# A change to a kernel

A Trainium2 kernel in raw Bass. Each change is traced through the code before it is run; then its result is given, and at the end why.

## The inputs

From the reference program:

~~~python
kernel_name = 'mk_adaln_d1_jaxref_r4_3e8f2e'
~~~

The reference program's inputs, by name, type and shape:

~~~text
L0_attn_x: float32 [4, 512, 512]
L0_attn_Wxproj: float32 [257, 512]
L0_attn_Winproj: float32 [128, 512]
L0_attn_Woutproj: float32 [512, 128]
L0_attn_conv_w: float32 [512, 1, 4]
L0_attn_conv_b: float32 [512]
L0_attn_A_log: float32 [128]
L0_attn_D: float32 [512]
L0_ffn_w_router: float32 [2, 512]
L0_ffn_w_fc: float32 [2, 2048, 512]
L0_ffn_w_proj: float32 [2, 512, 2048]
L0_c: float32 [4, 512]
L0_wmod: float32 [512, 3072]
~~~

## The kernel

This version passes the check below. Parts that the changes do not touch are left out, as marked.

~~~python
import concourse.bass as bass
from concourse import mybir
import numpy as np
from contextlib import ExitStack
F32 = mybir.dt.float32
F32R = mybir.dt.float32r
I32 = mybir.dt.int32
U32 = mybir.dt.uint32
ALU = mybir.AluOpType
ACT = mybir.ActivationFunctionType
P = 128
NB = 4
L = 512
DM = 512
S = 128
TAPS = 4
PAD = TAPS - 1
HID = 2048
NE = 2
TOK = NB * L
KT = DM // P
TJ = L // P
UNITS = (4, 4, 4, 3, 2)
NU = len(UNITS)
FIRST = (0, 4, 8, 12, 15)
NSUB = sum(UNITS)
WIDE = max(UNITS)
ROWS = NSUB * P
HB = 256
NHB = HID // HB
HM = HB // P
CH = 8
META = 4
XRING = 3
EPS = 1e-5
NO_TOKEN = 2 * TOK - 1
class Steps:
    def __init__(self, eng, sem):
        self.eng, self.sem, self.n = eng, sem, 0
    def mark(self, ins):
        ins.then_inc(self.sem, 1)
        self.n += 1
        return self.n
    def settle(self):
        self.eng.wait_ge(self.sem, self.n)
    def link(self, ins):
        self.mark(ins)
        self.settle()
def wait(eng, sem, count):
    if isinstance(count, int) and count <= 0:
        return
    eng.wait_ge(sem, count)
def build(nc, x, cT, wmod, wx, win, wout, conv_w, conv_b, A_log, Dvec, w_router, wffn, out):
    with ExitStack() as ctx:
        base = (nc.sbuf_base + 63) // 64 * 64
        def at(name, shape, dt, offset):
            return nc.alloc_sbuf_tensor_at(name, shape, dt, offset=base + offset)
        def sem(name):
            return ctx.enter_context(nc.semaphore(name))
        def psum(name):
            return ctx.enter_context(nc.psum_tensor(name, [P, 512], F32))
        CHB = CH * 512 * 4
        o_raw, o_whi = 0, CHB
        o_wlo = o_whi + 2 * CHB
        o_xs = o_wlo + 2 * CHB
        XSB = KT * ROWS * 4
        o_acc = o_xs + 2 * XSB
        AB = HM * WIDE * P * 4
        o_a = o_acc + NSUB * DM * 4
        o_const = o_a + 3 * AB
        raw = at("raw", [P, CH, 512], F32, o_raw)
        Whi = at("Whi", [P, 2, CH, 512], F32R, o_whi)
        Wlo = at("Wlo", [P, 2, CH, 512], F32R, o_wlo)
        XSfull = at("XSfull", [P, KT, ROWS], F32, o_xs)
        XSlo = at("XSlo", [P, KT, ROWS], F32R, o_xs)
        XShi = at("XShi", [P, KT, ROWS], F32R, o_xs + XSB)
        acc = at("acc", [P, NSUB, DM], F32, o_acc)
        ahi = at("ahi", [P, HM, WIDE * P], F32R, o_a)
        a_full = at("a_full", [P, HM, WIDE * P], F32, o_a + AB)
        alo = at("alo", [P, HM, WIDE * P], F32R, o_a + AB)
        twice_h = at("twice_h", [P, HM, WIDE * P], F32, o_a + 2 * AB)
        EARLY = CHB // (DM * 4)
        gb_row = [at(f"gb_row{n}", [P, DM], F32, (o_raw if n < 2 * EARLY else o_wlo - 2 * CHB) + n * DM * 4) for n in range(NSUB)]
        ZB = TJ * DM * 4
        res = at("res", [P, 2, TJ, DM], F32, o_whi + CHB)
        z = [at(f"z{b}", [P, TJ, DM], F32, o) for b, o in enumerate((o_wlo + CHB, o_wlo + CHB + ZB, o_raw, o_raw + ZB))]
        bc = at("bc", [P, NB, DM], F32, o_wlo + CHB)
        z2 = at("z2", [P, TJ, DM], F32, o_wlo + CHB + ZB)
        cur = [o_xs + XSB]
        limit = [o_const]
        def take(name, shape, dt=F32):
            o = cur[0]
            cur[0] += (int(np.prod(shape[1:])) * 4 + 31) // 32 * 32
            assert cur[0] <= limit[0], (name, cur[0] - limit[0])
            return at(name, shape, dt, o)
        x_in = take("x_in", [P, XRING, TJ, DM])
        eabs = take("eabs", [P, L])
        Bu = junk = eabs
# ... lines 99 to 102 left out
        hs = take("hs", [P, L])
        hT = [take("hT0", [P, KT, L + PAD]), at("hT1", [P, KT, L + PAD], F32, o_wlo)]
        xc = take("xc", [P, 2, KT, L])
        diag = take("diag", [P, 2, KT, P])
        wx_sb = take("wx_sb", [P, KT, 2 * S + 1])
        win_sb = take("win_sb", [P, KT, S])
        woutg = [take(f"woutg{b}", [P, DM]) for b in range(NB)]
        perm = take("perm", [P, TJ, P])
        rowT = take("rowT", [KT * NB, 3, P])
        ga_bc = at("ga_bc", [P, NB, DM], F32, o_xs)
        wm = [at(f"wm{n}", [P, KT, 512], F32, o) for n, o in enumerate((o_raw, o_raw + ZB, o_whi, o_whi + ZB, o_xs + ZB, o_xs + 2 * ZB))]
        cur[0], limit[0] = o_const, 229368 - base
        const = take
        wout_sb = const("wout_sb", [P, DM])
        ident = const("ident", [P, P])
        before = const("before", [P, P])
# ... lines 119 to 166 left out
        run = const("run", [P, 1])
        posI = const("posI", [P, 2, TJ], I32)
        offI = const("offI", [P, 2, TJ], I32)
        tokbat = const("tokbat", [P, NB * TJ, 2], I32)
        tokF = const("tokF", [P, NB * TJ])
        back = const("back", [P, NB * TJ])
        blkF = const("blkF", [P, NB * TJ])
        pback = const("pback", [P, 1])
        n0f = const("n0f", [P, 1])
        n0I = const("n0I", [P, 1], I32)
        gapI = const("gapI", [P, 1], I32)
        begun = const("begun", [P, NB * TJ])
        over = const("over", [P, 3])
        total = const("total", [P, 2])
        rest = const("rest", [P, 2])
        front = const("front", [P, NU + 1])
        width = const("width", [P, NU])
        reach = const("reach", [P, NU])
        behind = const("behind", [P, NU])
        taken = const("taken", [P, NU])
        ends = const("ends", [P, NU])
        startf = const("startf", [P, NU])
        startI = const("startI", [P, NU], I32)
        pickI = const("pickI", [P, NU + 1], I32)
        meta = const("meta", [P, 2, TJ, META])
        sorted_meta = const("sorted_meta", [P, NSUB, META])
        bank = [psum(f"bank{i}") for i in range(8)]
        pT = bank[0:2]
        pB, pC, pD, pX = bank[2:6]
        pO = bank[6:8]
        hP = (bank[0:2], bank[2:4])
        yP = bank[4:8]
        ga_dram = nc.dram_tensor("ga_rows", [NB, DM], F32, kind="Internal").ap()
        gb_dram = nc.dram_tensor("gb_rows", [NB, DM], F32, kind="Internal").ap()
        wd_dram = nc.dram_tensor("router_rows", [NB, DM], F32, kind="Internal").ap()
        meta_dram = nc.dram_tensor("sorted_rows", [ROWS, META], F32, kind="Internal").ap()
        s_c = sem("c_landed")
        s_wm = [sem(f"wmod_landed{i}") for i in range(6)]
        s_small = sem("small_landed")
        s_wt = sem("mixer_weights_landed")
        s_wr = sem("router_landed")
        s_gbc = sem("ga_broadcast_landed")
        s_bc = sem("router_rows_landed")
        s_md = sem("mod_stored")
        s_x = [sem(f"x_landed{b}") for b in range(NB)]
        s_raw = [sem("raw_fc_landed"), sem("raw_proj_landed")]
        s_mt = sem("sorted_meta_landed")
        s_x2o = [sem(f"residuals_stored{b}") for b in range(NB)]
        s_sc2 = [sem(f"meta_scattered{i}") for i in range(2)]
        SC2_TOTAL = (16 * (NB // 2 * TJ + 1), 16 * NB // 2 * TJ)
        s_gr = [sem(f"gb_row_landed{n}") for n in range(NSUB)]
        s_out = sem("out_scattered")
        s_pass = sem("waits_passed")
        s_const = sem("pool_consts")
        s_dconst = sem("dve_consts")
        s_sil = sem("silu_exp_done")
        s_silu = sem("silu_ready")
        s_cols = sem("mod_columns_ready")
        s_mm = sem("mod_row_done")
        s_wdb = sem("delta_weights_ready")
        s_Dga = sem("D_ga_ready")
        s_diag = sem("diagonals_ready")
        s_wg = sem("out_weights_ready")
        s_ga = sem("ga_ready")
        s_gb = sem("gb_ready")
        s_wd = sem("router_columns_ready")
        s_sm = sem("router_sums_done")
# ... lines 234 to 295 left out
        s_au = sem("a_used_first_half")
        s_yy = sem("y_done")
        s_yu = sem("y_used")
        s_or = sem("out_row_ready")
        NBLK = NB * TJ
        FROM_BACK = ROWS - P
        out_bank = (pO[0], pO[1], pX, pB)
        ORDER = (1, 2, 3, 0)
# ... lines 304 to 308 left out
        def _(sp):
            def load_wmod(n, row):
                sp.dma_start(wm[n][:, :, :], wmod[row]).then_inc(s_wm[n], 16)
            def load_x(b):
                wait(sp, s_x2, TJ * (b - XRING + 1))
                sp.dma_start(x_in[:, b % XRING], x[b]).then_inc(s_x[b], 16)
# ... lines 315 to 329 left out
            def store_rows(dram, n):
                sp.wait_ge(s_row, n + 1)
                for k in range(KT):
                    sp.dma_start(dram[:, P * k:P * k + P], rowT[NB * k:NB * k + NB, n, :]).then_inc(s_md, 16)
# ... lines 334 to 343 left out
            def store_residuals(b):
                sp.wait_ge(s_x2, TJ * (b + 1))
                sp.dma_start(out[L * b:L * b + L].rearrange("(j p) d -> p j d", p=P), res[:, b % 2]).then_inc(s_x2o[b], 16)
            def load_raw(hb, i):
                sp.dma_start(raw[:, 4 * i:4 * i + 4], wffn[hb, :, 4 * i:4 * i + 4]).then_inc(s_raw[i], 16)
# ... lines 349 to 363 left out
            sp.wait_ge(s_unit, 2)
            start_row = [sp.value_load(startI[0:1, u:u + 1], min_val=0, max_val=ROWS - P * UNITS[u]) for u in range(NU)]
            for i in range(2):
                sp.wait_ge(s_sc2[i], SC2_TOTAL[i])
            for u in range(NU):
                sp.dma_start(sorted_meta[:, FIRST[u]:FIRST[u] + UNITS[u], :],
                             meta_dram[bass.ds(start_row[u], P * UNITS[u]), :].rearrange("(s p) c -> p s c", p=P)).then_inc(s_mt, 16)
            with sp.Fori(2, NHB) as hb:
                for i in range(2):
                    sp.wait_ge(s_whi, CH * (hb - 1) + 4 * i + 4)
# ... lines 374 to 376 left out
        def _(pool):
            pool.memset(ident[:, :], 0.0).then_inc(s_const, 1)
            pool.memset(before[:, :], 1.0).then_inc(s_const, 1)
            pool.iota(tokbat[:, :, 0], pattern=[[P, NB * TJ]], base=0, channel_multiplier=1).then_inc(s_const, 1)
            pool.iota(tokbat[:, :, 1], pattern=[[1, NB], [0, TJ]], base=0, channel_multiplier=0).then_inc(s_const, 1)
            pool.memset(gap[:, :], 0.0).then_inc(s_const, 1)
            pool.iota(colidx[:, :].bitcast(I32), pattern=[[1, P]], base=0, channel_multiplier=0).then_inc(s_const, 1)
            pool.wait_ge(s_const, 6)
            pool.affine_select(out=ident[:, :], in_=ident[:, :], compare_op=ALU.not_equal, fill=1.0, base=0,
                               pattern=[[-1, P]], channel_multiplier=1).then_inc(s_const, 1)
            pool.affine_select(out=before[:, :], in_=before[:, :], compare_op=ALU.is_gt, fill=0.0, base=0,
                               pattern=[[1, P]], channel_multiplier=-1).then_inc(s_const, 1)
            pool.iota(gap[:, 1:2].bitcast(I32), pattern=[[0, 1]], base=NO_TOKEN,
                      channel_multiplier=0).then_inc(s_const, 1)
            pool.memset(meta[:, :, :, :], 0.0).then_inc(s_pad, 1)
            for u in range(NU):
                left = NSUB - FIRST[u] - UNITS[u]
                pool.memset(width[:, u:u + 1], float(UNITS[u])).then_inc(s_vec, 1)
                pool.memset(reach[:, u:u + 1], float(UNITS[u] + left)).then_inc(s_vec, 1)
                pool.memset(behind[:, u:u + 1], float(P * left)).then_inc(s_vec, 1)
            pool.wait_ge(s_const, 9)
            pool.wait_ge(s_pad, 1)
            def low(hb, c):
                pool.wait_ge(s_whi, CH * hb + c + 1)
                pool.tensor_tensor(Wlo[:, hb % 2, c, :], raw[:, c, :], Whi[:, hb % 2, c, :].bitcast(F32),
                                   ALU.subtract).then_inc(s_wlo, 1)
            for b in range(NB):
                wait(pool, s_sc2[b % 2], 16 * TJ * (b // 2))
                pool.tensor_copy(meta[:, b % 2, :, 1:3].bitcast(I32), tokbat[:, TJ * b:TJ * b + TJ, :]).then_inc(s_tid, 1)
                pool.wait_ge(s_pos, b + 1)
                pool.wait_ge(s_tw, b + 1)
                pool.wait_ge(s_tid, b + 1)
                for j in range(TJ):
                    pool.indirect_dma_start(out=meta_dram, out_offset=bass.IndirectOffsetOnAxis(ap=posI[:, b % 2, j:j + 1], axis=0),
                                            in_=meta[:, b % 2, j, :], in_offset=None).then_inc(s_sc2[b % 2], 16)
            pool.wait_ge(s_n0, 1)
            pool.indirect_dma_start(out=meta_dram, out_offset=bass.IndirectOffsetOnAxis(ap=gapI[:, 0:1], axis=0),
                                    in_=gap[:, :], in_offset=None).then_inc(s_sc2[0], 16)
            with pool.Fori(1, NHB) as hb:
                with pool.Fori(0, CH) as c:
                    low(hb, c)
            def gather_gb(n):
                pool.indirect_dma_start(out=gb_row[n][:, :], out_offset=None, in_=gb_dram,
                                        in_offset=bass.IndirectOffsetOnAxis(
                                            ap=sorted_meta[:, n, 2:3].bitcast(I32), axis=0)).then_inc(s_gr[n], 16)
            pool.wait_ge(s_md, 192)
            pool.wait_ge(s_mt, 16 * NU)
            pool.wait_ge(s_whi, CH * NHB)
            pool.wait_ge(s_wlo, CH * NHB)
            for b in range(NB):
                pool.wait_ge(s_x2o[b], 16)
            def gather_on(unit, rows):
                pool.wait_ge(s_h[0], unit + 1)
                for n in rows:
                    gather_gb(n)
            def add_rows(u):
                for n in range(FIRST[u], FIRST[u] + UNITS[u]):
                    pool.wait_ge(s_or, n + 1)
                    pool.indirect_dma_start(out=out, out_offset=bass.IndirectOffsetOnAxis(ap=sorted_meta[:, n, 1:2].bitcast(I32), axis=0),
                                            in_=acc[:, n, :], in_offset=None, bounds_check=TOK - 1, oob_is_err=False,
                                            compute_op=ALU.add).then_inc(s_out, 16)
            last = NU * (NHB - 1)
            gather_on(last - 2, range(0, 4))
            gather_on(last - 1, range(4, EARLY))
            pool.wait_ge(s_yy, NSUB * (NHB - 1))
            gather_on(last, range(EARLY, EARLY + 3))
            gather_on(last + 1, range(EARLY + 3, EARLY + 6))
            add_rows(0)
            gather_on(last + 2, range(EARLY + 6, NSUB))
            for u in range(1, NU):
                add_rows(u)
            pool.wait_ge(s_out, 16 * NSUB)
        @block.scalar
        def _(act):
            def guess1(b):
                act.wait_ge(s_zz, b + 1)
                act.activation(lnv[:, :], ve[:, :], ACT.Ln).then_inc(s_l0, 1)
                act.wait_ge(s_l0, b + 1)
                act.activation(r0[:, :], lnv[:, :], ACT.Exp, scale=-0.5).then_inc(s_r0, 1)
            def normalize1(b):
                act.wait_ge(s_rs, b + 1)
                if b >= 2:
                    act.wait_ge(s_mm, b - 1)
                for j in range(TJ):
                    act.activation(z[b][:, j, :], x_in[:, b % XRING, j, :], ACT.Identity, bias=nm[:, j:j + 1],
                                   scale=rs[:, j:j + 1]).then_inc(s_z, 1)
            def modulate1(b):
                wait(act, s_cv, KT * (b - 1))
                wait(act, s_pb, 2 * (b - 1))
                for k in range(KT):
                    act.wait_ge(s_zT, KT * b + k + 1)
                    act.activation(hT[b % 2][:, k, PAD:PAD + L], pT[k % 2][:, :], ACT.Identity,
                                   bias=cols[:, 0, k, b:b + 1], scale=cols[:, 1, k, b:b + 1]).then_inc(s_hT, 1)
            def last_tap(b):
                wait(act, s_y, TJ * (b - 1))
                for k in range(KT):
                    act.wait_ge(s_hT, KT * b + k + 1)
                    act.activation(xc[:, b % 2, k, :], hT[b % 2][:, k, PAD:PAD + L], ACT.Identity,
                                   bias=cb[:, k:k + 1], scale=cw[:, k, PAD:TAPS]).then_inc(s_y0, 1)
            def exp_minus_abs(b):
                act.wait_ge(s_pd, b + 1)
                wait(act, s_hm, b)
                wait(act, s_q, TJ * (b - 1))
                act.activation(eabs[:, :], pD[:, :], ACT.Abs).then_inc(s_ab, 1)
                act.wait_ge(s_ab, b + 1)
                act.activation(eabs[:, :], eabs[:, :], ACT.Exp, scale=-1.0).then_inc(s_u, 1)
            def log_part(b):
                act.wait_ge(s_w1, 2 * b + 2)
                act.activation(lw[:, :], w1[:, :], ACT.Ln).then_inc(s_lw, 1)
            def decay(b):
                act.wait_ge(s_dl, b + 1)
                act.activation(dA[:, :], delta[:, :], ACT.Exp, scale=Acol[:, 0:1]).then_inc(s_dA, 1)
            def guess2(b):
                act.wait_ge(s_ve2, b + 1)
                act.activation(lnv2[:, :], ve2[:, :], ACT.Ln).then_inc(s_l2, 1)
                act.wait_ge(s_l2, b + 1)
                act.activation(r02[:, :], lnv2[:, :], ACT.Exp, scale=-0.5).then_inc(s_r2, 1)
            def normalize2(b):
                act.wait_ge(s_rs2, b + 1)
                if b == 0:
                    act.wait_ge(s_zT, KT * 2)
                wait(act, s_pz, TJ * b)
                for j in range(TJ):
                    act.activation(z2[:, j, :], res[:, b % 2, j, :], ACT.Identity, bias=nm2[:, j:j + 1],
                                   scale=rs2[:, j:j + 1]).then_inc(s_z2, 1)
            def margin_exp(b):
                act.wait_ge(s_al, b + 1)
                act.activation(eal[:, :], al[:, :], ACT.Exp, scale=-1.0).then_inc(s_ea, 1)
            def diagonals(b):
                wait(act, s_y, TJ * (b - 1))
                for k in range(KT):
                    act.activation(diag[:, b % 2, k, :], ident[:, :], ACT.Identity, scale=Dga[:, k, b:b + 1]).then_inc(s_diag, 1)
            def split(hb, c):
                act.activation(Whi[:, hb % 2, c, :], raw[:, c, :], ACT.Copy).then_inc(s_whi, 1)
            def place(b):
# ... lines 512 to 517 left out
                for j in range(TJ):
# ... lines 519 to 523 left out
                    for k in range(KT):
                        act.activation(XSfull[:, k, bass.ds(first[j], P)], place_bank[b][j][:, P * k:P * k + P], ACT.Identity,
                                       bias=cols[:, 4, k, b:b + 1], scale=cols[:, 3, k, b:b + 1]).then_inc(s_e0, 1)
                    if b < NB - 1:
                        act.wait_ge(s_e0, KT * (n + 1))
                        act.activation(XSfull[:, :, bass.ds(first[j] + (FROM_BACK - P * n), P)],
                                       XSfull[:, :, bass.ds(first[j], P)], ACT.Copy).then_inc(s_e1, 1)
            act.preload_act_table_set("natural_log_exp_and_others")
            act.wait_ge(s_c, 16)
# ... lines 533 to 582 left out
            def high_rows(u):
                for k in range(KT):
                    act.activation(XShi[:, k, bass.ds(start_row[u], P * UNITS[u])], XSfull[:, k, bass.ds(start_row[u], P * UNITS[u])],
                                   ACT.Copy).then_inc(s_xhi, 1)
            def job(par, hb, u, between=()):
# ... lines 588 to 594 left out
                for m in range(HM):
# ... lines 596 to 598 left out
                    else:
                        wait(act, s_yy, NSUB * hb + FIRST[u])
                    act.activation(ahi[:, m, 0:w], twice_h[:, m, 0:w], ACT.Square, scale=0.5).then_inc(s_ah[m], 1)
                    act.activation(a_full[:, m, 0:w], twice_h[:, m, 0:w], ACT.Square, scale=0.5).then_inc(s_af[m], 1)
            def split_half(par, hb, i):
                act.wait_ge(s_raw[i], 16 * (hb + 1))
                for c in range(4 * i, 4 * i + 4):
                    act.activation(Whi[:, 1 - par, c, :], raw[:, c, :], ACT.Copy).then_inc(s_whi, 1)
# ... lines 607 to 615 left out
            def block_of_units(par, hb):
                job(par, hb, 0)
                act.wait_ge(s_yy, NSUB * hb)
                for u in range(1, NU):
                    job(par, hb, u)
                    if u in (1, 2):
                        split_half(par, hb + 1, u - 1)
# ... lines 623 to 627 left out
        def _(pe):
            def mod_columns(r):
                pe.wait_ge(s_wm[r], 16)
                if r in (2, 3):
                    pe.wait_ge(s_cols, r if r == 3 else 1)
                for m in range(KT):
                    for k in range(KT):
                        o = KT * NB * (r + 1) + NB * m
                        mm = pe.matmul(mod_bank[r][:, o:o + NB], wm[r][:, k, P * m:P * m + P], sc[:, NB * k:NB * k + NB],
                                       start=(k == 0), stop=(k == KT - 1))
                mm.then_inc(s_mm, 1)
            def turn_columns(n, src):
                o = P * (n + 1)
                pe.transpose(turn_bank[n][0:KT * NB, o:o + P], src.rearrange("p k b -> p (k b)"), ident[:, :]).then_inc(s_tr, 1)
            def router_sums():
                pe.wait_ge(s_cols, 5)
                for n in range(2):
                    pe.wait_ge(s_wd, KT * (n + 1))
                    for k in range(KT):
                        o = KT * NB * 7 + NB * n
                        mm = pe.matmul(pO[0][:, o:o + NB], ones[:, :], wdcol[:, n, k, :], start=(k == 0), stop=(k == KT - 1))
                    mm.then_inc(s_sm, 1)
            def transposes1(b):
                for k in range(KT):
                    if k < 2:
                        wait(pe, s_e0, KT * TJ * (b - 2))
                    wait(pe, s_hT, KT * b + k - 1)
                    for j in range(TJ):
                        if k == 0:
                            pe.wait_ge(s_z, TJ * b + j + 1)
                        mm = pe.transpose(pT[k % 2][:, P * j:P * j + P], z[b][:, j, P * k:P * k + P], ident[:, :])
                    mm.then_inc(s_zT, 1)
            def delta_product(b):
                wait(pe, s_dl, b)
                for k in range(KT):
                    pe.wait_ge(s_hT, KT * b + k + 1)
                    mm = pe.matmul(pD[:, :], wdb[:, k, :], hT[b % 2][:, k, PAD:PAD + L], start=(k == 0), stop=(k == KT - 1))
                mm.then_inc(s_pd, 1)
            def C_product(b):
                wait(pe, s_hm, b)
                for k in range(KT):
                    mm = pe.matmul(pC[:, :], wx_sb[:, k, S:2 * S], hT[b % 2][:, k, PAD:PAD + L],
                                   start=(k == 0), stop=(k == KT - 1))
                mm.then_inc(s_pb, 1)
            def B_product(b):
                wait(pe, s_x2, TJ * b)
                for k in range(KT):
                    mm = pe.matmul(pB[:, :], wx_sb[:, k, 0:S], hT[b % 2][:, k, PAD:PAD + L],
                                   start=(k == 0), stop=(k == KT - 1))
                mm.then_inc(s_pb, 1)
            def state_product(b):
                for k in range(KT):
                    pe.wait_ge(s_cv, KT * b + k + 1)
                    mm = pe.matmul(pX[:, :], win_sb[:, k, :], xc[:, b % 2, k, :], start=(k == 0), stop=(k == KT - 1))
                mm.then_inc(s_px, 1)
# ... lines 683 to 699 left out
            def state_output(b, j):
                pe.matmul(out_bank[j][:, :], hs[:, P * j:P * j + P], woutg[b][:, :], start=False, stop=True).then_inc(s_y, 1)
            def prefix(b):
                pe.wait_ge(s_m1, b + 1)
                pe.wait_ge(s_x2, TJ * (b + 1))
                pe.matmul(pO[0][:, 0:TJ], before[:, :], m1[:, :], start=True, stop=True).then_inc(s_pf, 1)
                pe.matmul(pO[0][:, TJ:2 * TJ], ones[:, :], m1[:, :], start=True, stop=True).then_inc(s_pf, 1)
            def permuted_block(b, j):
                n = TJ * b + j
                if j < 2:
                    pe.wait_ge(s_hT, KT * min(b + 3, NB))
                if b < NB - 1 or j < 2:
                    wait(pe, s_e0, KT * (n - 1))
                pe.wait_ge(s_pm, n + 1)
                pe.wait_ge(s_z2, n + 1)
                for k in range(KT):
                    mm = pe.transpose(place_bank[b][j][:, P * k:P * k + P], z2[:, j, P * k:P * k + P], perm[:, j, :])
                mm.then_inc(s_pz, 1)
# ... lines 718 to 777 left out
            PARTS = ((0, 0), (0, 1), (1, 0))
            W, XS, A = (Whi, Wlo), (XShi, XSlo), (ahi, alo)
            def fc(par, hb, u, landing=False):
                i, w = NU * hb + u, P * UNITS[u]
                def body(pieces):
# ... lines 783 to 808 left out
            def proj(par, hb, u):
                i = NU * hb + u
                def body(experts):
                    for m in range(HM):
                        for s in range(UNITS[u]):
                            for n, (ap, wp) in enumerate(PARTS):
                                mm = pe.matmul(yP[s][:, :], A[ap][:, m, P * s:P * s + P], W[wp][:, par, 4 + 2 * experts[s] + m, :],
                                               start=(m == 0 and n == 0), stop=(m == HM - 1 and n == 2))
                            if m == HM - 1:
                                mm.then_inc(s_yy, 1)
                        if m < HM - 1:
                            mm.then_inc(s_au, 1)
                wait(pe, s_yu, NSUB * hb + FIRST[u])
                for m in range(HM):
                    pe.wait_ge(s_al2[m], i + 1)
# ... lines 824 to 833 left out
            def fc_weights_ready(hb):
                pe.wait_ge(s_whi, CH * hb + CH // 2)
                pe.wait_ge(s_wlo, CH * hb + CH // 2)
            def proj_weights_ready(hb):
                pe.wait_ge(s_whi, CH * (hb + 1))
                pe.wait_ge(s_wlo, CH * (hb + 1))
            def rest_of_block(par, hb, last=False):
                fc(par, hb, 1)
                proj_weights_ready(hb)
                proj(par, hb, 0)
                for u in range(2, NU):
                    fc(par, hb, u)
                    proj(par, hb, u - 1)
                if not last:
                    fc_weights_ready(hb + 1)
                    fc(1 - par, hb + 1, 0)
                proj(par, hb, NU - 1)
# ... lines 851 to 870 left out
        def _(dve):
            own = Steps(dve, s_dve)
            def stats(rows, stt, mvt, vet, done):
                if rows is not None:
                    for j in range(TJ):
                        own.mark(dve.bn_stats(stt[:, j, :], rows(j)))
                own.settle()
                dve.sem_inc(s_pass, 1)
                for j in range(TJ):
                    own.mark(dve.bn_aggr(mvt[:, j, :], stt[:, j, :]))
                own.settle()
                dve.tensor_scalar(vet[:, :], mvt[:, :, 1], EPS, None, ALU.add).then_inc(done, 1)
            def newton(vet, guess, tmp, rst, mvt, nmt, ready):
                own.link(dve.tensor_tensor(tmp[:, :], guess[:, :], guess[:, :], ALU.mult))
                own.link(dve.tensor_tensor(tmp[:, :], tmp[:, :], vet[:, :], ALU.mult))
                own.link(dve.tensor_scalar(tmp[:, :], tmp[:, :], -0.5, 1.5, ALU.mult, ALU.add))
                own.link(dve.tensor_tensor(rst[:, :], guess[:, :], tmp[:, :], ALU.mult))
                dve.scalar_tensor_tensor(nmt[:, :], mvt[:, :, 0], -1.0, rst[:, :], ALU.mult, ALU.mult).then_inc(ready, 1)
            def stats1(b):
                dve.wait_ge(s_x[b], 16)
                wait(dve, s_rs, b)
                stats(lambda j: x_in[:, b % XRING, j, :], st, mv, ve, s_zz)
            def newton1(b):
                dve.wait_ge(s_r0, b + 1)
                dve.wait_ge(s_zz, b + 1)
                wait(dve, s_z, TJ * b)
                newton(ve, r0, tt, rs, mv, nm, s_rs)
            def conv(b, tap, ks, done):
                for k in ks:
                    if tap == 0:
                        dve.wait_ge(s_y0, KT * b + k + 1)
                    else:
                        dve.wait_ge(s_dve, done[k])
                    ins = dve.scalar_tensor_tensor(xc[:, b % 2, k, :], hT[b % 2][:, k, tap:tap + L],
                                                   cw[:, k, tap:tap + 1], xc[:, b % 2, k, :], ALU.mult, ALU.add)
                    if tap < PAD - 1:
                        done[k] = own.mark(ins)
                    else:
                        ins.then_inc(s_cv, 1)
            def softplus_residue(b):
                dve.wait_ge(s_u, b + 1)
                dve.tensor_scalar(w1[:, :], eabs[:, :], 1.0, None, ALU.add).then_inc(s_w1, 1)
                dve.wait_ge(s_w1, 2 * b + 1)
                own.link(dve.scalar_tensor_tensor(eabs[:, :], w1[:, :], -1.0, eabs[:, :], ALU.add, ALU.subtract))
                dve.sem_inc(s_w1, 1)
            def softplus(b):
                dve.wait_ge(s_lw, b + 1)
                own.link(dve.tensor_tensor(lw[:, :], lw[:, :], eabs[:, :], ALU.subtract))
                dve.scalar_tensor_tensor(delta[:, :], pD[:, :], 0.0, lw[:, :], ALU.max, ALU.add).then_inc(s_dl, 1)
            def scan(b):
                dve.wait_ge(s_dl, b + 1)
                dve.wait_ge(s_pb, 2 * b + 2)
                own.link(dve.tensor_tensor(Bu[:, :], delta[:, :], pB[:, :], ALU.mult))
                dve.wait_ge(s_px, b + 1)
                dve.tensor_tensor(Bu[:, :], Bu[:, :], pX[:, :], ALU.mult).then_inc(s_bu, 1)
                dve.wait_ge(s_bu, b + 1)
                dve.wait_ge(s_dA, b + 1)
                wait(dve, s_y, TJ * b)
                own.link(dve.tensor_tensor_scan(hs[:, :], dA[:, :], Bu[:, :], 0.0, ALU.mult, ALU.add))
                dve.tensor_tensor(hs[:, :], hs[:, :], pC[:, :], ALU.mult).then_inc(s_hm, 1)
            def residual(b, n):
                j = ORDER[n]
                dve.wait_ge(s_y, TJ * b + n + 1)
                if n == 0:
                    if b >= 2:
                        dve.wait_ge(s_x2o[b - 2], 16)
                dve.tensor_tensor(res[:, b % 2, j, :], out_bank[j][:, :], x_in[:, b % XRING, j, :], ALU.add).then_inc(s_x2, 1)
            def row_stats2(b, n):
                j = ORDER[n]
                dve.wait_ge(s_x2, TJ * b + n + 1)
                if n == 0:
                    wait(dve, s_rs2, b)
                own.mark(dve.bn_stats(st2[:, j, :], res[:, b % 2, j, :]))
            def stats2(b):
                stats(None, st2, mv2, ve2, s_ve2)
            def newton2(b):
                dve.wait_ge(s_r2, b + 1)
                dve.wait_ge(s_ve2, b + 1)
                wait(dve, s_z2, TJ * b)
                newton(ve2, r02, tt2, rs2, mv2, nm2, s_rs2)
            def margin_products(b):
                if b == 0:
                    dve.wait_ge(s_bc, 16 * NB)
                for j in range(TJ):
                    dve.wait_ge(s_x2, TJ * (b + 1))
                    wait(dve, s_q, TJ * b + j)
                    dve.tensor_tensor_reduce(junk[:, :], res[:, b % 2, j, :], bc[:, b, :], 1.0, 0.0, ALU.mult, ALU.add,
                                             q[:, j:j + 1]).then_inc(s_q, 1)
            def margins(b):
                dve.wait_ge(s_rs2, b + 1)
                dve.wait_ge(s_q, TJ * (b + 1))
                wait(dve, s_ea, b)
                own.mark(dve.tensor_tensor(lg[:, :], q[:, :], rs2[:, :], ALU.mult))
                own.link(dve.tensor_scalar(tt2[:, :], nm2[:, :], scal[:, 0, b:b + 1], scal[:, 1, b:b + 1], ALU.mult, ALU.add))
                own.link(dve.tensor_tensor(lg[:, :], lg[:, :], tt2[:, :], ALU.add))
                wait(dve, s_pf, 2 * b)
                dve.tensor_scalar(m1[:, :], lg[:, :], 0.0, None, ALU.is_gt).then_inc(s_m1, 1)
                dve.scalar_tensor_tensor(al[:, :], lg[:, :], -1.0, lg[:, :], ALU.mult, ALU.max).then_inc(s_al, 1)
            def candidates(b):
                dve.wait_ge(s_m1, b + 1)
                own.link(dve.tensor_tensor(pos[:, :], m1[:, :], back[:, TJ * b:TJ * b + TJ], ALU.mult))
                own.mark(dve.tensor_tensor(pos[:, :], pos[:, :], tokF[:, TJ * b:TJ * b + TJ], ALU.add))
                own.mark(dve.tensor_scalar(cand[:, :], m1[:, :], pback[:, 0:1], tokF[:, 0:1], ALU.mult, ALU.add))
            def ranks(b):
                dve.wait_ge(s_pf, 2 * b + 2)
                own.settle()
                own.mark(dve.tensor_tensor(place_col[:, :], cand[:, :], pO[0][:, 0:TJ], ALU.subtract))
                own.link(dve.tensor_tensor_scan(incl[:, :], ones[:, 0:TJ], pO[0][:, TJ:2 * TJ], run[:, 0:1], ALU.mult, ALU.add))
                own.mark(dve.tensor_copy(run[:, :], incl[:, TJ - 1:TJ]))
                own.link(dve.tensor_tensor(excl[:, :], incl[:, :], pO[0][:, TJ:2 * TJ], ALU.subtract))
                wait(dve, s_e0, KT * TJ * (b - 1))
                dve.tensor_tensor(offI[:, b % 2, :], blkF[:, TJ * b:TJ * b + TJ], excl[:, :], ALU.subtract).then_inc(s_off, 1)
                own.link(dve.tensor_tensor(rank[:, :], excl[:, :], pO[0][:, 0:TJ], ALU.add))
                dve.sem_inc(s_rk, 1)
            def permutations(b):
                wait(dve, s_pz, TJ * b)
                for j in range(TJ):
                    dve.tensor_scalar(perm[:, j, :], colidx[:, :], place_col[:, j:j + 1], None, ALU.is_equal).then_inc(s_pm, 1)
            def positions(b):
                wait(dve, s_sc2[b % 2], 16 * TJ * (b // 2))
                dve.tensor_tensor(posI[:, b % 2, :], pos[:, :], rank[:, :], ALU.subtract).then_inc(s_pos, 1)
            def top_weight(b):
                dve.wait_ge(s_ea, b + 1)
                own.link(dve.tensor_scalar(den[:, :], eal[:, :], 1.0, None, ALU.add))
                dve.wait_ge(s_pad, 1)
                dve.reciprocal(meta[:, b % 2, :, 0:1], den[:, :].rearrange("p (j o) -> p j o", o=1)).then_inc(s_tw, 1)
            def mod_columns(r, n, one):
                o = KT * NB * (r + 1)
                dve.wait_ge(s_mm, r + 1)
                return dve.tensor_scalar(cols[:, n, :, :].rearrange("p k b -> p (k b)"), mod_bank[r][:, o:o + KT * NB], one, None, ALU.add)
# ... lines 1001 to 1022 left out
            def clamp(n, signal):
                g = cols[:, n, :, :].rearrange("p k b -> p (k b)")
                own.mark(dve.tensor_scalar(sign[:, :], g, 0.0, 2.0, ALU.is_ge, ALU.mult))
                own.link(dve.scalar_tensor_tensor(size[:, :], g, -1.0, g, ALU.mult, ALU.max))
                own.link(dve.tensor_scalar(size[:, :], size[:, :], 0.25, None, ALU.max))
                dve.scalar_tensor_tensor(g, sign[:, :], -1.0, size[:, :], ALU.add, ALU.mult).then_inc(signal, 1)
            def turned_rows(n):
                o = P * (n + 1)
                dve.wait_ge(s_tr, n + 1)
                dve.tensor_copy(rowT[:, n, :], turn_bank[n][0:KT * NB, o:o + P]).then_inc(s_row, 1)
            def router_columns(n, src):
                for k in range(KT):
                    dve.tensor_scalar(wdcol[:, n, k, :], cols[:, src, k, :], wdiff[:, k:k + 1], None, ALU.mult).then_inc(s_wd, 1)
            def out_weights(b):
                dve.wait_ge(s_gbc, 16 * NB)
                dve.tensor_tensor(woutg[b][:, :], wout_sb[:, :], ga_bc[:, b, :], ALU.mult).then_inc(s_wg, 1)
            def lows(cs):
                for c in cs:
                    dve.wait_ge(s_whi, c + 1)
                    dve.tensor_tensor(Wlo[:, 0, c, :], raw[:, c, :], Whi[:, 0, c, :].bitcast(F32), ALU.subtract).then_inc(s_wlo, 1)
# ... lines 1043 to 1060 left out
            dve.wait_ge(s_A, 1)
            dve.tensor_scalar(Acol[:, :], Acol[:, :], -1.0, None, ALU.mult).then_inc(s_An, 1)
            dve.wait_ge(s_wt, 48)
            for k in range(KT):
                ins = dve.tensor_scalar(wdb[:, k, :], ones[:, :], wx_sb[:, k, 2 * S:2 * S + 1], None, ALU.mult)
                if k < KT - 1:
                    own.mark(ins)
                else:
                    ins.then_inc(s_wdb, 1)
            dve.wait_ge(s_wr, 16)
# ... lines 1071 to 1076 left out
            for k in range(KT):
                dve.tensor_scalar(Dga[:, k, :], cols[:, 2, k, :], Dv[:, k:k + 1], None, ALU.mult).then_inc(s_Dga, 1)
            taps = {}
            conv(0, 0, range(KT), taps)
# ... lines 1081 to 1092 left out
            for b in range(NB):
# ... lines 1094 to 1101 left out
                if nxt:
# ... lines 1103 to 1105 left out
                    between = [lambda: conv(b + 1, 1, (2,), taps), lambda: conv(b + 1, 1, (3,), taps),
                               lambda: conv(b + 1, 2, (0,), taps), lambda: conv(b + 1, 2, (1,), taps)]
                else:
                    lows(range(4))
                for n in range(TJ):
                    residual(b, n)
                    if nxt:
                        between[n]()
                    else:
                        row_stats2(b, n)
                if nxt:
# ... lines 1117 to 1150 left out
            for j in range(TJ):
# ... lines 1152 to 1154 left out
                for k in range(KT):
                    dve.tensor_scalar(XSfull[:, k, bass.ds(first[j] + (FROM_BACK - P * n), P)], place_bank[b][j][:, P * k:P * k + P],
                                      cols[:, 3, k, b:b + 1], cols[:, 4, k, b:b + 1], ALU.mult, ALU.add).then_inc(s_e1d, 1)
            dve.tensor_scalar(gapI[:, :], tokF[:, 0:1], n0f[:, 0:1], None, ALU.add).then_inc(s_n0, 1)
            positions(b)
            top_weight(b)
            start_row = [dve.value_load(startI[0:1, u:u + 1], min_val=0, max_val=ROWS - P * UNITS[u]) for u in range(NU)]
            def low_rows(u):
                for k in range(KT):
                    dve.wait_ge(s_xhi, KT * u + k + 1)
                    dve.tensor_tensor(XSlo[:, k, bass.ds(start_row[u], P * UNITS[u])], XSfull[:, k, bass.ds(start_row[u], P * UNITS[u])],
                                      XShi[:, k, bass.ds(start_row[u], P * UNITS[u])].bitcast(F32), ALU.subtract).then_inc(s_xlo, 1)
            def twice(par, hb, u):
                i, w = NU * hb + u, P * UNITS[u]
                for m in range(HM):
                    dve.wait_ge(s_relu[m], i + 1)
                    dve.tensor_tensor(twice_h[:, m, 0:w], twice_h[:, m, 0:w], hP[(par + u) % 2][m][:, 0:w], ALU.add).then_inc(s_q2[m], 1)
            def low(hb, u):
                i, w = NU * hb + u, P * UNITS[u]
                for m in range(HM):
                    dve.wait_ge(s_af[m], i + 1)
                    dve.tensor_tensor(alo[:, m, 0:w], a_full[:, m, 0:w], ahi[:, m, 0:w].bitcast(F32),
                                      ALU.subtract).then_inc(s_al2[m], 1)
            def accumulate(mode, hb, u):
                for s in range(UNITS[u]):
                    n = FIRST[u] + s
                    dve.wait_ge(s_yy, NSUB * hb + n + 1)
                    if mode == "first":
                        dve.tensor_copy(acc[:, n, :], yP[s][:, :]).then_inc(s_yu, 1)
                    else:
                        dve.tensor_tensor(acc[:, n, :], acc[:, n, :], yP[s][:, :], ALU.add).then_inc(s_yu, 1)
            def finish_rows(u):
                if u == 0:
                    dve.wait_ge(s_mt, 16 * NU)
                for n in range(FIRST[u], FIRST[u] + UNITS[u]):
                    dve.wait_ge(s_yu, NSUB * (NHB - 1) + n + 1)
                    dve.wait_ge(s_gr[n], 16)
                    dve.scalar_tensor_tensor(acc[:, n, :], acc[:, n, :], sorted_meta[:, n, 0:1], gb_row[n][:, :], ALU.mult,
                                             ALU.mult).then_inc(s_or, 1)
            low_rows(0)
            low_rows(1)
            lows(range(4, CH))
            for u in range(NU):
                twice(0, 0, u)
                if u + 2 < NU:
                    low_rows(u + 2)
                if u > 0:
                    accumulate("first", 0, u - 1)
                low(0, u)
            def block_of_units(par, hb, mode="add"):
                twice(par, hb, 0)
                accumulate(mode, hb - 1, NU - 1)
                low(hb, 0)
                for u in range(1, NU):
                    twice(par, hb, u)
                    accumulate("add", hb, u - 1)
                    low(hb, u)
            block_of_units(1, 1, "first")
            for hb in range(2, NHB - 1):
                block_of_units(hb % 2, hb)
            twice(1, NHB - 1, 0)
            accumulate("add", NHB - 2, NU - 1)
            low(NHB - 1, 0)
            for u in range(1, NU):
                twice(1, NHB - 1, u)
                accumulate("add", NHB - 1, u - 1)
                low(NHB - 1, u)
                finish_rows(u - 1)
            accumulate("add", NHB - 1, NU - 1)
            finish_rows(NU - 1)
def kernel(**inputs):
    import concourse.bacc as bacc
    from concourse.bass_utils import run_bass_kernel_spmd as run_spmd
    a = {k.removeprefix("L0_"): np.asarray(v) for k, v in inputs.items()}
    def rows(m):
        return m.reshape(m.shape[0] // P, P, -1).transpose(1, 0, 2)
    fc = a["ffn_w_fc"].reshape(NE, NHB, HB, KT, P).transpose(1, 4, 0, 3, 2).reshape(NHB, P, CH // 2, 512)
    proj = a["ffn_w_proj"].reshape(NE, DM, NHB, HM, P).transpose(2, 4, 0, 3, 1).reshape(NHB, P, CH // 2, 512)
    arrays = {
        "x": a["attn_x"].reshape(NB, TJ, P, DM).transpose(0, 2, 1, 3),
        "cT": rows(a["c"].T).reshape(P, KT * NB),
        "wmod": a["wmod"].reshape(KT, P, 6, DM).transpose(2, 1, 0, 3),
        "wx": rows(a["attn_Wxproj"].T),
        "win": rows(a["attn_Winproj"].T),
        "wout": a["attn_Woutproj"].T,
        "conv_w": rows(a["attn_conv_w"].reshape(DM, TAPS)),
        "conv_b": a["attn_conv_b"].reshape(KT, P).T,
        "A_log": a["attn_A_log"].reshape(S, 1),
        "Dvec": a["attn_D"].reshape(KT, P).T,
        "w_router": rows(a["ffn_w_router"].T),
        "wffn": np.concatenate([fc, proj], axis=2),
    }
    arrays = {k: np.ascontiguousarray(v) for k, v in arrays.items()}
    nc = bacc.Bacc("TRN2", target_bir_lowering=False, num_devices=1)
    args = [nc.dram_tensor(k, v.shape, mybir.dt.from_np(v.dtype), kind="ExternalInput").ap() for k, v in arrays.items()]
    out = nc.dram_tensor("out", (TOK, DM), F32, kind="ExternalOutput").ap()
    build(nc, *args, out)
    r = run_spmd(nc, [arrays], core_ids=[0])
    return r.results[0]["out"].reshape(NB, L, DM)
~~~

## The check

Each version is built for the chip and then run in the instruction-level simulator with its race detector on. The run must end, and the outputs must be finite and agree with the reference within bounds. A version can fail by a data race, a semaphore race, a deadlock, NaN or inf, wrong values, a read of memory that it has not written, or a refusal by the build. The simulator fills memory that was never written with NaN and refuses most reads of bytes that still belong to an earlier tile.

## Change 1, to the kernel above

~~~diff
--- before.py
+++ after.py
@@ -79,8 +79,11 @@
         a_full = at("a_full", [P, HM, WIDE * P], F32, o_a + AB)
         alo = at("alo", [P, HM, WIDE * P], F32R, o_a + AB)
         twice_h = at("twice_h", [P, HM, WIDE * P], F32, o_a + 2 * AB)
-        EARLY = CHB // (DM * 4)
-        gb_row = [at(f"gb_row{n}", [P, DM], F32, (o_raw if n < 2 * EARLY else o_wlo - 2 * CHB) + n * DM * 4) for n in range(NSUB)]
+        OWN = FIRST[NU - 2]
+        def old_weights(name, i):
+            return at(name, [P, DM], F32, (o_raw if i < 2 * CHB // (DM * 4) else o_wlo - 2 * CHB) + i * DM * 4)
+        GATES = (0, 1, 2, 3, NSUB - 2, NSUB - 1, 4, 5, 6, 7, 8, 9, 10, 11, 12, 13, 14)
+        gb_row = [old_weights(f"gb_row{n}", GATES.index(n)) for n in range(NSUB)]
         ZB = TJ * DM * 4
         res = at("res", [P, 2, TJ, DM], F32, o_whi + CHB)
         z = [at(f"z{b}", [P, TJ, DM], F32, o) for b, o in enumerate((o_wlo + CHB, o_wlo + CHB + ZB, o_raw, o_raw + ZB))]
@@ -190,6 +193,8 @@
         pickI = const("pickI", [P, NU + 1], I32)
         meta = const("meta", [P, 2, TJ, META])
         sorted_meta = const("sorted_meta", [P, NSUB, META])
+        own_row = [old_weights(f"own_row{n}", NSUB + n) for n in range(UNITS[NU - 2])] + \
+                  [const(f"own_row{n}", [P, DM]) for n in range(UNITS[NU - 2], NSUB - OWN)]
         bank = [psum(f"bank{i}") for i in range(8)]
         pT = bank[0:2]
         pB, pC, pD, pX = bank[2:6]
@@ -215,6 +220,9 @@
         s_sc2 = [sem(f"meta_scattered{i}") for i in range(2)]
         SC2_TOTAL = (16 * (NB // 2 * TJ + 1), 16 * NB // 2 * TJ)
         s_gr = [sem(f"gb_row_landed{n}") for n in range(NSUB)]
+        s_own = [sem(f"own_row_landed{n}") for n in range(NSUB - OWN)]
+        s_pre = [sem(f"own_row_{what}") for what in ("scaled", "added")]
+        s_clear = sem("own_rows_cleared")
         s_out = sem("out_scattered")
         s_pass = sem("waits_passed")
         s_const = sem("pool_consts")
@@ -389,6 +397,8 @@
             pool.iota(gap[:, 1:2].bitcast(I32), pattern=[[0, 1]], base=NO_TOKEN,
                       channel_multiplier=0).then_inc(s_const, 1)
             pool.memset(meta[:, :, :, :], 0.0).then_inc(s_pad, 1)
+            for n in range(UNITS[NU - 2], NSUB - OWN):
+                pool.memset(own_row[n][:, :], 0.0).then_inc(s_clear, 1)
             for u in range(NU):
                 left = NSUB - FIRST[u] - UNITS[u]
                 pool.memset(width[:, u:u + 1], float(UNITS[u])).then_inc(s_vec, 1)
@@ -425,26 +435,48 @@
             pool.wait_ge(s_wlo, CH * NHB)
             for b in range(NB):
                 pool.wait_ge(s_x2o[b], 16)
-            def gather_on(unit, rows):
+            def gather_own(n):
+                pool.indirect_dma_start(out=own_row[n - OWN][:, :], out_offset=None, in_=out,
+                                        in_offset=bass.IndirectOffsetOnAxis(ap=sorted_meta[:, n, 1:2].bitcast(I32), axis=0),
+                                        bounds_check=TOK - 1, oob_is_err=False).then_inc(s_own[n - OWN], 16)
+            def unit_begun(unit):
                 pool.wait_ge(s_h[0], unit + 1)
-                for n in rows:
-                    gather_gb(n)
             def add_rows(u):
                 for n in range(FIRST[u], FIRST[u] + UNITS[u]):
                     pool.wait_ge(s_or, n + 1)
                     pool.indirect_dma_start(out=out, out_offset=bass.IndirectOffsetOnAxis(ap=sorted_meta[:, n, 1:2].bitcast(I32), axis=0),
                                             in_=acc[:, n, :], in_offset=None, bounds_check=TOK - 1, oob_is_err=False,
                                             compute_op=ALU.add).then_inc(s_out, 16)
+            def put_rows(u):
+                for n in range(FIRST[u], FIRST[u] + UNITS[u]):
+                    pool.wait_ge(s_or, n + 1)
+                    pool.indirect_dma_start(out=out, out_offset=bass.IndirectOffsetOnAxis(ap=sorted_meta[:, n, 1:2].bitcast(I32), axis=0),
+                                            in_=acc[:, n, :], in_offset=None, bounds_check=TOK - 1,
+                                            oob_is_err=False).then_inc(s_out, 16)
             last = NU * (NHB - 1)
-            gather_on(last - 2, range(0, 4))
-            gather_on(last - 1, range(4, EARLY))
+            unit_begun(last - 2)
+            for n in range(4):
+                gather_gb(n)
+            pool.wait_ge(s_clear, NSUB - OWN - UNITS[NU - 2])
+            for n in range(NSUB - 2, NSUB):
+                gather_own(n)
+            unit_begun(last - 1)
+            for n in (NSUB - 2, NSUB - 1, 4, 5):
+                gather_gb(n)
             pool.wait_ge(s_yy, NSUB * (NHB - 1))
-            gather_on(last, range(EARLY, EARLY + 3))
-            gather_on(last + 1, range(EARLY + 3, EARLY + 6))
-            add_rows(0)
-            gather_on(last + 2, range(EARLY + 6, NSUB))
-            for u in range(1, NU):
+            unit_begun(last)
+            for n in range(6, OWN):
+                gather_gb(n)
+            unit_begun(last + 1)
+            for n in range(OWN, NSUB - 2):
+                gather_gb(n)
+                gather_own(n)
+            for n in range(NSUB - OWN):
+                pool.wait_ge(s_own[n], 16)
+            for u in range(NU - 2):
                 add_rows(u)
+            for u in range(NU - 2, NU):
+                put_rows(u)
             pool.wait_ge(s_out, 16 * NSUB)
         @block.scalar
         def _(act):
@@ -1183,14 +1215,36 @@
                         dve.tensor_copy(acc[:, n, :], yP[s][:, :]).then_inc(s_yu, 1)
                     else:
                         dve.tensor_tensor(acc[:, n, :], acc[:, n, :], yP[s][:, :], ALU.add).then_inc(s_yu, 1)
-            def finish_rows(u):
+            def finish_rows(u, rows=slice(None)):
                 if u == 0:
                     dve.wait_ge(s_mt, 16 * NU)
-                for n in range(FIRST[u], FIRST[u] + UNITS[u]):
+                for n in range(FIRST[u], FIRST[u] + UNITS[u])[rows]:
                     dve.wait_ge(s_yu, NSUB * (NHB - 1) + n + 1)
                     dve.wait_ge(s_gr[n], 16)
                     dve.scalar_tensor_tensor(acc[:, n, :], acc[:, n, :], sorted_meta[:, n, 0:1], gb_row[n][:, :], ALU.mult,
                                              ALU.mult).then_inc(s_or, 1)
+            prepared = {n: i + 1 for i, n in enumerate((NSUB - 2, NSUB - 1, *range(OWN, NSUB - 2)))}
+            def prepare_rows(rows):
+                for n in rows:
+                    if prepared[n] == 1:
+                        dve.wait_ge(s_mt, 16 * NU)
+                    dve.wait_ge(s_yu, NSUB * (NHB - 2) + n + 1)
+                    dve.wait_ge(s_gr[n], 16)
+                    dve.scalar_tensor_tensor(acc[:, n, :], acc[:, n, :], sorted_meta[:, n, 0:1], gb_row[n][:, :], ALU.mult,
+                                             ALU.mult).then_inc(s_pre[0], 1)
+                for n in rows:
+                    dve.wait_ge(s_pre[0], prepared[n])
+                    dve.wait_ge(s_own[n - OWN], 16)
+                    dve.tensor_tensor(acc[:, n, :], acc[:, n, :], own_row[n - OWN][:, :], ALU.add).then_inc(s_pre[1], 1)
+            def last_rows(u):
+                rows = range(FIRST[u], FIRST[u] + UNITS[u])
+                for n in rows:
+                    dve.wait_ge(s_yy, NSUB * (NHB - 1) + n + 1)
+                    dve.wait_ge(s_pre[1], prepared[n])
+                    dve.scalar_tensor_tensor(gb_row[n][:, :], yP[n - FIRST[u]][:, :], sorted_meta[:, n, 0:1], gb_row[n][:, :],
+                                             ALU.mult, ALU.mult).then_inc(s_yu, 1)
+                    dve.wait_ge(s_yu, NSUB * (NHB - 1) + n + 1)
+                    dve.tensor_tensor(acc[:, n, :], acc[:, n, :], gb_row[n][:, :], ALU.add).then_inc(s_or, 1)
             low_rows(0)
             low_rows(1)
             lows(range(4, CH))
@@ -1215,13 +1269,18 @@
             twice(1, NHB - 1, 0)
             accumulate("add", NHB - 2, NU - 1)
             low(NHB - 1, 0)
-            for u in range(1, NU):
+            early = ((), (NSUB - 2, NSUB - 1), (OWN, OWN + 1), (OWN + 2,))
+            for u in range(1, NU - 1):
                 twice(1, NHB - 1, u)
+                prepare_rows(early[u])
                 accumulate("add", NHB - 1, u - 1)
                 low(NHB - 1, u)
-                finish_rows(u - 1)
-            accumulate("add", NHB - 1, NU - 1)
-            finish_rows(NU - 1)
+                finish_rows(u - 1, slice(2) if u == NU - 2 else slice(None))
+            twice(1, NHB - 1, NU - 1)
+            finish_rows(NU - 3, slice(2, None))
+            low(NHB - 1, NU - 1)
+            last_rows(NU - 2)
+            last_rows(NU - 1)
 def kernel(**inputs):
     import concourse.bacc as bacc
     from concourse.bass_utils import run_bass_kernel_spmd as run_spmd
~~~

### Trace

1. The diff, hunk by hunk.
 - `EARLY` goes; `OWN`, `old_weights` and `GATES` come in, and every `gb_row[n]` gets a new offset.
 - `own_row` adds five [P, DM] tiles, three over old weights and two in the constants.
 - New semaphores are `s_own` (5), `s_pre` (2) and `s_clear` (1).
 - Pool clears the two constant tiles.
 - Pool's tail gains `gather_own` and `put_rows`, its gathers are reordered, and `add_rows` moves to the end, for units 0 to 2.
 - DVE gains `prepare_rows` and `last_rows`; `finish_rows` takes a slice.
 - The last block of DVE is reordered.

2. Addresses. CHB = 16384, so raw is 0..16383, Whi[0] 16384..32767, Whi[1] 32768..49151, Wlo[0] 49152..65535 and Wlo[1] starts at 65536. Slot i < 16 lies at 2048·i. Slot 16 is 49152 - 32768 + 32768 = 49152, Wlo[0] chunk 0. By `GATES`, rows 0..3 take slots 0..3, rows 15 and 16 slots 4 and 5, rows 4 and 5 slots 6 and 7, rows 6..13 slots 8..15, and row 14 slot 16. `own_row[0..2]` take slots 17..19, Wlo[0] chunks 1..3. All 17 rows appear once in `GATES`. No two tiles overlap, and none reaches Whi[1] or Wlo[1], which block 7 uses.

3. Are those bytes free when the gathers write? Slots 0..7 are raw, last read by the high and low splits; Pool has waited `s_whi` >= 64 and `s_wlo` >= 64. Slots 8..19 are Whi[0] and Wlo[0], last used by block 6. `pool.wait_ge(s_yy, NSUB * (NHB - 1))` asks for 119, all projections of block 6. PE's order puts every fc of block 6 before its last projection, and the skill page on the TensorEngine says matmuls complete in program order. The gathers of rows 6..14 and of own rows 12..14 come after that wait; rows 15, 16, 4 and 5, gathered before it, touch only raw. That closes it.

4. The constant tiles. `range(3, 5)` makes two memsets, so `s_clear` reaches 2. The wait is 17 - 12 - 3 = 2, before the gathers of own rows 15 and 16, whose tiles are `own_row[3]` and `own_row[4]`. They grow the constants by 4096 bytes. The region is 229368 - 198656 = 30712 less base; lines declaring most constants are left out, so the total cannot be formed. Semaphores grow by eight.

5. What if a row is the gap's? Its token is 4095, and `bounds_check=TOK - 1, oob_is_err=False` skips the read. In `own_row[3..4]` zero remains. In `own_row[0..2]` the low weights of block 6 remain, bytes written earlier through `Wlo` and ordered by the `s_wlo` wait. They are finite. The polluted acc row is dropped by the same bound in `put_rows`. Neither NaN nor a wrong output follows.

6. Does the read of `out` see the residuals? Pool waits all four `s_x2o[b]` before any `gather_own`. Writes to `out` begin only after `pool.wait_ge(s_own[n], 16)` for all five, one semaphore per gather. The full 16 on each means landed data. Reads are thus ordered on both sides.

7. Can plain puts collide with accumulating adds in flight? The DMA page of the Trainium skill warns that an accumulate beside another write of the same bytes loses one. Adds cover units 0..2 and puts units 3..4. Each token is scattered to one sorted row, and the units partition 17 blocks of 128; `assign_units` is left out, so the disjointness rests on the old version, where an overlapping row would have been added twice. Hence the actual rows differ. Whether the detector resolves rows: the unordered plain scatters into `meta_dram`, four per batch, are already of this sort. A mixed accumulate and plain pair is new, but the addressed bytes are disjoint.

8. DVE, trip u = 1 of block 7. `prepare_rows((15, 16))`: waits `s_mt`, then `s_yu` >= 17·6 + 16 = 118 and 119, reached by `accumulate("add", NHB - 2, NU - 1)`, then `s_gr[15]` and `s_gr[16]`. The multiplies bring `s_pre[0]` to 1 and 2; the adds wait those values, so the same-engine read after write is fenced, then wait `s_own[3]` and `s_own[4]`. Pool issued these after `unit_begun(33)` and `unit_begun(34)`, both in block 6, needing nothing that DVE does later.

9. Trip u = 2 prepares 12 and 13; trip u = 3 prepares 14. Pool must have passed `unit_begun(36)`, `s_h[0]` >= 37, block 7's unit 1. The body of `fc` is left out, but DVE has by then passed `twice(1, 7, 2)`, which follows unit 2's fc on PE. No cycle. Counts: `prepared` is 15→1, 16→2, 12→3, 13→4, 14→5, the issue order exactly. `s_yu` for row 12 wants 102 + 13 = 115, already met.

10. Could removing `accumulate(7, 3)` ahead of `low(7, 4)` break the a tiles? `alo` lies on `a_full`. `low` waits `s_af[m]`; ACT's write of the same bytes must already follow PE's reads of unit 3's `alo`. One printed branch waits `s_yy` >= 119 + 15; the other half is left out in `job`, beside PE's `s_au` after m = 0. DVE inherits ACT's ordering through `s_af`, and the m = 0 mark covers the `alo` matmul since n = 2 is last in each s. Closed as far as printed lines show.

11. Does that reorder deadlock? `low(7, 4)` needs ACT's unit 4 squares, which need projection (7, 3) through `s_yy` 134. That projection waits `s_yu` >= 119 + 12 = 131, given by `accumulate(7, 2)` in trip 3, and `s_al2` from `low(7, 3)` in trip 3. Both precede. Projection (7, 4) waits `s_yu` >= 134, given by the three multiplies of `last_rows(3)`, after `low(7, 4)`. Unit 3 itself needs nothing from those. No cycle.

12. `last_rows`. For n = 12: `s_yy` >= 132, `s_pre[1]` >= 3, multiply yP[0] by weight and gate into `gb_row[12]` in place, `s_yu` = 132. The wait for 132 fences the following add, then `s_or` = 13. Operands: one PSUM tensor input, one SBUF tensor, an SBUF pointer scalar; legal for VectorE under the one-PSUM-input rule. Banks: unit 4 reuses yP[0..1] only after 134, when all three reads are complete. Rows 15 and 16 give 135 and 136.

13. Value: acc holds (sum of blocks 0..6)·w·g + own, then y7·w·g is added. Equal to the former residual plus scaled sum, and the plain put replaces the residual that is already inside. Units 0..2 still add with `finish_rows`.

14. `s_or` order: rows 0..3, 4..7, then 8, 9 through `slice(2)`, 10, 11 through `slice(2, None)`, then 12..16. Pool's wait for n + 1 therefore names row n every time. `s_out` totals 12 + 5 = 17 DMAs, 272, as the final wait asks.

15. No fault is found in the printed lines. The riskiest access is the gather of `out` followed by plain puts beside adds; the `s_x2o` waits, the five `s_own` waits and disjoint rows close it. Residual doubt lies in the unseen constant total and the detector's handling of mixed scatters. The forecast is a pass.

Verdict before the run: it passes the check (chance of passing: 82 in 100).

### Result

The version passed the check. It also gave the right result on a Trainium2 chip.

## Why change 1 passed

A near version deadlocked:

~~~text
DeadlockException: Deadlock detected!
simulate(): machine quiescent with 5 timeline(s) still parked — deadlock:
  The program has branches, so an instruction said to be still to come may never run.
  Core 0: PE is stuck at I-10625 (EventSemaphore, just before kernel.py:848): y_used (Sem238) is 131 and must be >= 134. Everything found on this core that adds to it has run; DVE I-12461 (TensorTensor, kernel.py:1218) is the last in program order.
[cut]
~~~

From that version to this one:

~~~diff
--- before.py
+++ after.py
@@ -224,5 +224,4 @@
         s_pre = [sem(f"own_row_{what}") for what in ("scaled", "added")]
         s_clear = sem("own_rows_cleared")
-        s_tail = sem("own_row_finished")
         s_out = sem("out_scattered")
         s_pass = sem("waits_passed")
@@ -1244,6 +1243,6 @@
                     dve.wait_ge(s_pre[1], prepared[n])
                     dve.scalar_tensor_tensor(gb_row[n][:, :], yP[n - FIRST[u]][:, :], sorted_meta[:, n, 0:1], gb_row[n][:, :],
-                                             ALU.mult, ALU.mult).then_inc(s_tail, 1)
-                    dve.wait_ge(s_tail, n - OWN + 1)
+                                             ALU.mult, ALU.mult).then_inc(s_yu, 1)
+                    dve.wait_ge(s_yu, NSUB * (NHB - 1) + n + 1)
                     dve.tensor_tensor(acc[:, n, :], acc[:, n, :], gb_row[n][:, :], ALU.add).then_inc(s_or, 1)
             low_rows(0)
~~~

PE's projection of unit 4 in the last block starts behind `wait(pe, s_yu, NSUB * hb + FIRST[u])`, which is 17·7 + 15 = 134. Every addition to `s_yu` counts one release of a `yP` bank.

The change removes `accumulate("add", NHB - 1, u - 1)` for unit 3, whose three rows took the count from 131 to 134. `last_rows(NU - 2)` must supply them. It does so on the multiply that reads `yP[n - FIRST[u]]`, the last PSUM read of each row: `ALU.mult, ALU.mult).then_inc(s_yu, 1)`. Rows 12, 13 and 14 give 132, 133 and 134. The next line, `dve.wait_ge(s_yu, NSUB * (NHB - 1) + n + 1)`, also orders the add of `gb_row[n]` behind that multiply.

The near version put the increment on `s_tail`. Its message fits exactly: PE is stuck with `y_used` at 131 needing 134, and the last instruction adding to it is a DVE TensorTensor, most likely the final add of `accumulate` for unit 2 (119 + 12 = 131). Without that projection `s_yy` cannot pass 134, so `last_rows(NU - 1)` cannot start. The rule comes from the code's own wait and the message: while the PE still waits for that count, the counted release must still be given, on the read that replaces the old one or behind it.

The trace in hindsight. The forecast was right. Step 11 decided it: it took the 134 from the wait in `proj`, assigned 131 to `accumulate(7, 2)` and the last three to the multiplies of `last_rows(3)`, and found no cycle. Step 12 adds that the multiply is the PSUM read, so banks are released in time.

One statement is false, without effect on the verdict: step 1 says that every `gb_row[n]` gets a new offset, but rows 0 to 3 keep slots 0 to 3, as step 2's own mapping shows. 

The pass settles the constant space of step 4 and the detector's handling of adds beside plain puts in step 7. Step 7's disjoint rows rested on `assign_units`, left out, and on an inference from the old adds; the right result on the chip supports it for these inputs. Steps 9 and 10 rested partly on the unprinted parts of `body` and `job`.

To carry over. When a change replaces the instruction that drains a PSUM bank, check that the semaphore the PE counts for reuse is still incremented once the last PSUM read has completed, for example on that read or on a later compute instruction of that engine, up to the highest value any later projection waits for.
